# A change to a kernel

A Trainium2 kernel in raw Bass. Each change is traced through the code before it is run; then its result is given, and at the end why.

## The inputs

The reference program's inputs, by name, type and shape:

~~~text
r_dense: float32 [2048, 13]
r_sparse: int32 [2048, 26]
L0_rec_tables: float32 [26, 1250, 32]
L0_rec_lin_sparse_w: float32 [26, 1250]
L0_rec_lin_dense_w: float32 [13]
L0_rec_conv1_w: float32 [128, 676]
L0_rec_conv1_b: float32 [128]
L0_rec_conv2_w: float32 [128, 1664]
L0_rec_conv2_b: float32 [128]
L0_rec_cin_w: float32 [128, 1]
L0_rec_cin_b: float32 [1]
L0_rec_W1: float32 [845, 1024]
L0_rec_b1: float32 [1024]
L0_rec_W2: float32 [1024, 512]
L0_rec_b2: float32 [512]
L0_rec_W3: float32 [512, 256]
L0_rec_b3: float32 [256]
L0_rec_deep_w: float32 [256, 1]
L0_rec_deep_b: float32 [1]
L0_rec_bias: float32 [1]
~~~

## The kernel

This version passes the check below. Parts that the changes do not touch are left out, as marked.

~~~python
from contextlib import ExitStack
import numpy as np
import concourse.bass as bass
from concourse import mybir
F32 = mybir.dt.float32
F32R = mybir.dt.float32r
I32 = mybir.dt.int32
ALU = mybir.AluOpType
ACT = mybir.ActivationFunctionType
AX_X = mybir.AxisListType.X
P = 128
B, M, V, D, ND = 2048, 26, 1250, 32, 13
ROW = D + 1
TILES = B // P
STEP_D = 8
STEPS = D // STEP_D
Q = STEP_D // 2
COLS = STEP_D * P
CHUNK = 512
H = 64
PAIRS = M // 2
K1 = 3
NU = PAIRS + K1
F1N, F2N, F3N = 1024, 512, 256
KD = 7
DEEP_ROWS = M * ROW + ND
LAST_E = M * ROW - (KD - 1) * P
LAST_K = LAST_E + ND
GROUPS = B // CHUNK
QUARTER = P // 4
PAIR_ROWS = ((1, slice(QUARTER, 3 * QUARTER)), (0, slice(0, QUARTER)), (0, slice(3 * QUARTER, P)))
def second_of_pair(p):
    return int(QUARTER <= p < 3 * QUARTER)
ACCS = [(0, m) for m in range(F1N // P)] + [(1, m) for m in range(F2N // P)] + [(2, m) for m in range(F3N // P)]
LAYER_ROWS = (KD, F1N // P, F2N // P)
HIDDEN = (F1N + F2N) // P
assert len(ACCS) % 2 == 0
PER_GROUP = 16
ORDER = [0, 1, 2, 3, 8, 4, 5, 9, 6, 7, 10, 11, 12]
BY_PE = (3, 4, 6, 7, 9, 10)
assert sorted(ORDER) == list(range(PAIRS))
BY_DMA = tuple(n for n in range(PAIRS) if n not in BY_PE)
STEP_WORK = (
# ... lines 44 to 54 left out
LEFT = STEP_WORK[1][1]
SL_DEEP = 1
DEEP_PARTS = range(0, 3), range(3, 5), range(5, KD)
SLOTS = 3
PRO_FILLS = 6
DUMPS = 2
def step_fills(sl, ahead):
    fills = [use for kind, what in STEP_WORK if kind == "fill" for use in what]
    if ahead == 0 and sl == STEPS - 1:
        fills = [use for use in fills if not is_k(use)]
    if ahead == 0 or sl != SL_DEEP:
        fills = [use for use in fills if not is_d(use)]
    return fills
def is_k(use):
    return isinstance(use, tuple) and use[0] == "K"
def is_d(use):
    return isinstance(use, tuple) and use[0] == "D"
def is_product(use):
    return isinstance(use, int)
def group_of(n):
    return int(2 * ORDER[n] >= PER_GROUP)
assert all(group_of(BY_PE[i]) != group_of(BY_PE[i + 1]) for i in range(0, len(BY_PE), 2))
def fill_at(sl, use, ahead):
    return sum(len(step_fills(i, ahead)) for i in range(sl)) + step_fills(sl, ahead).index(use)
def before(place, ahead):
    past = [(-1, use) for use in step_fills(STEPS - 1, 1)]
    here = [(sl, use) for sl in range(STEPS) for use in step_fills(sl, ahead)]
    return (past + here)[len(past) + place - SLOTS]
TILE_FILLS = sum(len(step_fills(sl, 1)) for sl in range(STEPS))
assert TILE_FILLS % SLOTS == 0 and PRO_FILLS % SLOTS == 0
AHEAD = 6, 15, 23
assert AHEAD[-1] <= M
ROW_LOADS = 4
def feature_pairs():
    rows = [(k, p) for k in range(K1) for p in range(P)]
    pairs = {(0, h): (h, h) for h in range(M)}
    free = [r for r in rows if r not in pairs]
    for h in range(M):
        for m in range(h + 1, M):
            pairs[free.pop(0)] = (h, m)
    return pairs
def build(nc, table, sparse, dense_t, lin_dense, pair_a, pair_b, diag_a, diag_b, w2rows, conv1_b, conv2_b,
          cin_w, scalars, W1, b1, W2, b2, W3, b3, deep_w, select, low_rows, ident_f, out):
    with ExitStack() as ctx:
        def sb(name, shape, dt=F32):
            return ctx.enter_context(nc.sbuf_tensor(name, shape, dt))
        def pb(name, shape, dt=F32):
            return ctx.enter_context(nc.psum_tensor(name, shape, dt))
        def sem(name):
            return ctx.enter_context(nc.semaphore(name))
        deep_t = sb("deep_t", [P, KD, B])
# ... lines 106 to 122 left out
        IDX_N = TILES * M
        def at_start(n, first_col, pattern, **sizes):
            return sum2[:, first_col:first_col + n].rearrange(pattern, **sizes)
# ... lines 126 to 134 left out
        def sc(name, shape, dt=F32):
            return cin.enter_context(nc.sbuf_tensor(name, shape, dt))
        idx_all = sc("idx_all", [P, TILES, M], I32)
        idx_stage = sc("idx_stage", [P, M], I32)
        emb = sc("emb", [P, M, ROW])
        low_of = sc("low_of", [P, 1])
        x0_raw = [sc(f"x0_raw{i}", [P, CHUNK]) for i in range(2)]
        x0_high = sc("x0_high", [P, CHUNK], F32R)
        x0_less = sc("x0_less", [P, CHUNK])
        sel = sc("sel", [P, NU, P], F32R)
        w1s = sc("w1s", [P, K1, P])
        w2s = sc("w2s", [P, PAIRS, H])
        sq = [sc(f"sq{k}", [P, COLS]) for k in range(K1)]
        hp = [sc(f"hp{i}", [P, COLS]) for i in range(len(BY_PE))]
        xb = [sc(f"xb{i}", [P, COLS]) for i in range(len(BY_DMA))]
        x0t = [sc(f"x0t{i}", [P, CHUNK], F32R) for i in range(STEPS)]
        xk = [sc(f"xk{i}", [P, COLS]) for i in range(2)]
        r1 = sc("r1", [P, STEPS, CHUNK])
        r2 = sc("r2", [P, STEPS, CHUNK])
        cin.close()
        x_hi = sb("x_hi", [P, KD, CHUNK], F32R)
        x_lo = sb("x_lo", [P, KD, CHUNK], F32R)
# ... lines 157 to 163 left out
        bc = [pb(f"bc{i}", [P, COLS]) for i in range(SLOTS)]
        xn = pb("xn", [P, CHUNK])
        y2 = pb("y2", [P, CHUNK])
        x0_rows = nc.dram_tensor("x0_rows", (TILES, M * ROW, P), F32, kind="Internal").ap()
        idx_loaded = sem("idx_loaded")
        ident_loaded = sem("ident_loaded")
        sel_loaded = sem("sel_loaded")
        w1_loaded = sem("w1_loaded")
# ... lines 172 to 178 left out
        pads_cleared = sem("pads_cleared")
# ... lines 180 to 184 left out
        gathered = sem("gathered")
        lin_done = sem("lin_done")
        x0_loaded = [sem(f"x0_loaded{i}") for i in range(2)]
        x0_rounded = sem("x0_rounded")
        x0t_made = sem("x0t_made")
        deep_copied = sem("deep_copied")
        dumped = sem("dumped")
        spread = [sem(f"spread{i}") for i in range(len(BY_DMA))]
        filled = sem("filled")
# ... lines 194 to 200 left out
        r1_step = sem("r1_step")
        r2_step = sem("r2_step")
# ... lines 203 to 213 left out
        ALL_STEPS = TILES * STEPS
        def filled_by(t, sl, use, ahead):
            return t * TILE_FILLS + (PRO_FILLS + fill_at(sl, use, ahead) + 1)
        def slot_of(sl, use, ahead):
            return fill_at(sl, use, ahead) % SLOTS
        def squared_by(s, k):
            return s * K1 + (K1 + k + 1)
        def multiplied_by(s, n):
            return s * PAIRS + (n + 1)
        def contracted_by(s, n):
            return s * PAIRS + (n + 1)
        def k_contracted_by(s, c):
            return s * 2 + (2 + c + 1)
        def product(n):
            return hp[BY_PE.index(n)] if n in BY_PE else xb[BY_DMA.index(n)]
        GATHERED = 16 * M
        DEEP_N = len(DEEP_PARTS)
        FOLDS = 2
        SUMS = STEPS - 1 + FOLDS
        def over_tiles(eng, tile):
            tile(0, True, 2)
            with eng.Fori(1, TILES - 2) as t:
                tile(t, False, 2)
            tile(TILES - 2, False, 1)
            tile(TILES - 1, False, 0)
        N_ACC = len(ACCS)
        def over_groups(eng, group):
            group(0, True, False)
            with eng.Fori(1, GROUPS - 1) as g:
                group(g, False, False)
            group(GROUPS - 1, False, True)
        X_AFTER = {F1N // P + i: range(2 * i, min(2 * i + 2, KD)) for i in range(-(-KD // 2))}
        def x_tile(k):
            return slice(0, LAST_K if k == KD - 1 else P)
        def weights_by(g, a):
            return g * (16 * N_ACC // 2) + 16 * (a // 2 + 1)
        block = ctx.enter_context(nc.Block())
        IDENT_LOADED, SEL_LOADED, W1_LOADED, W2_LOADED, DEEP_LOADED, END_LOADED = 32, 32, 80, 48, 64, 112
        @block.sync
        def _(sp):
            sp.dma_start(raw_idx, sparse.rearrange("(t p) m -> p t m", p=P)).then_inc(idx_loaded, 16)
            sp.dma_start(idf[:, :], ident_f).then_inc(ident_loaded, 16)
            sp.dma_start(low_of[:, :], low_rows).then_inc(ident_loaded, 16)
            for i in range(2):
                half = slice(i * NU // 2, (i + 1) * NU // 2)
                sp.dma_start(hp[i][:, :].rearrange("p (u o) -> p u o", o=P), select[:, half, :]).then_inc(sel_loaded, 16)
            for dst, src in ((bias1[:, :], conv1_b.rearrange("(p o) -> p o", o=1)), (w1a, pair_a), (w1b, pair_b),
                             (da, diag_a), (db, diag_b)):
                sp.dma_start(dst, src).then_inc(w1_loaded, 16)
            sp.dma_start(w2s[:, :, :], w2rows).then_inc(w2_loaded, 16)
            for c in range(2):
                sp.dma_start(bias2[H * c:H * c + H, :], conv2_b[H:2 * H].rearrange("(p o) -> p o", o=1)).then_inc(w2_loaded, 16)
            for dst, src in ((deep_t[LAST_E:LAST_K, KD - 1, :], dense_t),
                             (bd1[:, :], b1), (bd2[:, :], b2), (bd3[:, :], b3)):
# ... lines 268 to 275 left out
            def load_weights(a):
                layer, m = ACCS[a]
                sp.dma_start(w_raw[a % 2][:, 0:LAYER_ROWS[layer], :], (W1, W2, W3)[layer][m]).then_inc(w_loaded[a % 2], 16)
            load_weights(0)
            def hold():
                sp.sem_inc(sp_held, 1)
            def dump(t):
                sp.wait_ge(deep_copied, t * DEEP_N + DEEP_N)
                hold()
                cols = bass.ds(t * P, P)
                sp.dma_start(x0_rows[bass.ds(t, 1), 0:(KD - 1) * P, :].rearrange("t (k p) b -> p (t k) b", p=P),
                             deep_t[:, 0:KD - 1, cols]).then_inc(dumped, 16)
                sp.dma_start(x0_rows[bass.ds(t, 1), (KD - 1) * P:M * ROW, :].rearrange("t p b -> p (t b)"),
                             deep_t[0:LAST_E, KD - 1, cols]).then_inc(dumped, 16)
            def await_dump(t):
                sp.wait_ge(dumped, t * (16 * DUMPS) + 16 * DUMPS)
                hold()
            def load_rows(t, sl):
                for c in range(2):
                    first = sl * STEP_D + c * Q
                    rows = x0_rows[bass.ds(t, 1), :, :].rearrange("t (m e) b -> (t m) e b", e=ROW)
                    src = rows[:, first:first + Q, :].rearrange("m d b -> m (d b)")
                    for half in range(2):
                        start = H * c + half
                        sp.dma_start(x0_raw[sl % 2][start:start + 2 * M:2, :], src).then_inc(x0_loaded[sl % 2], 16)
            def spread_by_dma(t, sl, i):
                for f, parts in PAIR_ROWS:
                    first = (2 * ORDER[BY_DMA[i]] + f) * ROW + sl * STEP_D
                    row = x0_rows[bass.ds(t, 1), first:first + STEP_D, :].rearrange("t d b -> t (d b)")
                    sp.dma_start(xb[i][parts, :], row.to_broadcast([parts.stop - parts.start, COLS])).then_inc(spread[i], 16)
            def tile(t, is_first, ahead):
                for sl in range(STEPS):
                    s = t * STEPS + sl
                    for i, n in enumerate(BY_DMA):
                        if not (is_first and sl == 0):
                            sp.wait_ge(contracted, contracted_by(s - 1, n))
                            hold()
                        spread_by_dma(t, sl, i)
                    if sl == SL_DEEP + 1 and ahead > 0:
                        await_dump(t + 1)
                    if sl < 2 or ahead > 0:
                        sp.wait_ge(x0t_made, s + 1)
                        hold()
                        load_rows(t + (sl + 2) // STEPS, (sl + 2) % STEPS)
                    if sl == SL_DEEP and ahead > 0:
                        dump(t + 1)
            dump(0)
            await_dump(0)
            sp.wait_ge(pads_cleared, 2)
            for sl in range(2):
                load_rows(0, sl)
            over_tiles(sp, tile)
            sp.wait_ge(contracted, ALL_STEPS * PAIRS)
            load_weights(1)
            def deep_group(g, is_first, is_last):
                for a in range(N_ACC):
                    if not (is_last and a + 2 >= N_ACC):
                        sp.wait_ge(w_low, g * N_ACC + (a + 1))
                        hold()
                        load_weights((a + 2) % N_ACC)
            over_groups(sp, deep_group)
            sp.wait_ge(row_ready, GROUPS)
            sp.dma_start(out.rearrange("(g n) -> g n", n=CHUNK),
                         orow[0:32 * (GROUPS - 1) + 1:32, :]).then_inc(stored, 16)
            sp.wait_ge(stored, 16)
        @block.gpsimd
        def _(pool):
            nc.gpsimd.iota(field_base, [[0, TILES], [V, M]], base=0, channel_multiplier=0).then_inc(iota_done, 1)
            for x in x0_raw:
                nc.gpsimd.memset(x[:, :], 0.0).then_inc(pads_cleared, 1)
            def hold():
                pool.sem_inc(pool_held, 1)
            def stage(t):
                hold()
                nc.gpsimd.tensor_copy(idx_stage[:, :], idx_all[:, bass.ds(t, 1), :].rearrange("p a m -> p (a m)")).then_inc(idx_staged, 1)
                pool.wait_ge(idx_staged, t + 1)
                hold()
            def gather(fields):
                for m in fields:
                    nc.gpsimd.indirect_dma_start(
                        out=emb[:, m, :], out_offset=None, in_=table,
                        in_offset=bass.IndirectOffsetOnAxis(ap=idx_stage[:, m:m + 1], axis=0)).then_inc(gathered, 16)
            def make_x0t(s, sl):
                pool.wait_ge(x0_rounded, s + 1)
                nc.gpsimd.tensor_tensor(x0t[sl][:, :], x0_high[:, :], x0_less[:, :], ALU.add).then_inc(x0t_made, 1)
            def add_up(t, sl, r, step, read, each, out_sum):
                s = t * STEPS + sl
                pool.wait_ge(read, s * each + each)
                if sl > 1:
                    pool.wait_ge(step, t * SUMS + (sl - 1))
                nc.gpsimd.tensor_tensor(r[:, 0, :], r[:, 0, :], r[:, sl, :], ALU.add).then_inc(step, 1)
                if sl == STEPS - 1:
                    pool.wait_ge(step, t * SUMS + (STEPS - 1))
                    nc.gpsimd.tensor_tensor(r[:, 0, 0:2 * P], r[:, 0, 0:2 * P], r[:, 0, 2 * P:4 * P], ALU.add).then_inc(step, 1)
                    pool.wait_ge(step, t * SUMS + STEPS)
                    nc.gpsimd.tensor_tensor(out_sum[:, bass.ds(t * P, P)], r[:, 0, 0:P], r[:, 0, P:2 * P], ALU.add).then_inc(step, 1)
            pool.wait_ge(idx_step, 4)
            stage(0)
            gather(range(M))
            def free_emb(t, dense_turned):
                pool.wait_ge(filled, dense_turned)
                pool.wait_ge(lin_done, t + 1)
                stage(t + 1)
            for sl in range(2):
                make_x0t(sl, sl)
            free_emb(0, DEEP_N)
            gather(range(AHEAD[2]))
            def tile(t, is_first, ahead):
                def next_x0t(sl):
                    s = t * STEPS + sl
                    if sl >= 2:
                        pool.wait_ge(filled, filled_by(t, sl - 2, BY_PE[-1], ahead))
                    elif not is_first:
                        pool.wait_ge(filled, filled_by(t - 1, sl + 2, BY_PE[-1], 1))
                    if sl < 2 or ahead > 0:
                        make_x0t(s + 2, (sl + 2) % STEPS)
                if ahead > 0:
                    gather(range(AHEAD[2], M))
                if not is_first:
                    add_up(t - 1, STEPS - 1, r2, r2_step, y2_read, 1, sum2)
                next_x0t(0)
                add_up(t, 1, r1, r1_step, xn_read, 2, sum1)
                next_x0t(1)
                if ahead > 1:
                    free_emb(t + 1, filled_by(t, SL_DEEP, ("D", DEEP_N - 1), ahead))
                    gather(range(AHEAD[0]))
                add_up(t, 2, r1, r1_step, xn_read, 2, sum1)
                add_up(t, 1, r2, r2_step, y2_read, 1, sum2)
                next_x0t(2)
                if ahead > 1:
                    gather(range(AHEAD[0], AHEAD[1]))
                add_up(t, 3, r1, r1_step, xn_read, 2, sum1)
                next_x0t(3)
                add_up(t, 2, r2, r2_step, y2_read, 1, sum2)
                if ahead > 1:
                    gather(range(AHEAD[1], AHEAD[2]))
# ... lines 412 to 414 left out
        def _(dve):
            dve.wait_ge(idx_loaded, 16)
            nc.vector.tensor_scalar(wrapped, raw_idx, 0.0, float(V), ALU.is_lt, ALU.mult).then_inc(idx_step, 1)
            dve.wait_ge(idx_step, 1)
            nc.vector.tensor_tensor(wrapped, wrapped, raw_idx, ALU.add).then_inc(idx_step, 1)
# ... lines 420 to 433 left out
            dve.wait_ge(w1_step, 5)
            nc.vector.tensor_scalar(w1s[0:M, 0, :], w1s[0:M, 0, :], 4.0, None, ALU.mult).then_inc(w1_step, 1)
            dve.wait_ge(w1_step, 6)
            nc.vector.tensor_tensor(w1s[0:M, 0, :], w1s[0:M, 0, :], diag, ALU.add).then_inc(w1_step, 1)
            dve.wait_ge(end_loaded, END_LOADED)
            nc.vector.tensor_reduce(bias_out[:, :], sc3[:, :], AX_X, ALU.add).then_inc(bias_summed, 1)
            def sum_linear(t):
                dve.wait_ge(gathered, t * GATHERED + GATHERED)
                nc.vector.tensor_reduce(lin_sum[:, bass.ds(t, 1)], emb[:, 0:M, D], AX_X, ALU.add).then_inc(lin_done, 1)
            sum_linear(0)
            def tile(t, is_first, ahead):
                for sl in range(STEPS):
                    s = t * STEPS + sl
                    start = is_first and sl == 0
                    for n in range(PAIRS):
                        if n == 0:
                            dve.wait_ge(xk_made, s * 2 + 2)
                        if n in BY_PE:
                            dve.wait_ge(filled, filled_by(t, sl, n, ahead))
                            if not start:
                                dve.wait_ge(contracted, contracted_by(s - 1, n))
                            x = bc[slot_of(sl, n, ahead)]
                        else:
                            i = BY_DMA.index(n)
                            dve.wait_ge(spread[i], s * (16 * len(PAIR_ROWS)) + 16 * len(PAIR_ROWS))
                            x = xb[i]
                        nc.vector.tensor_tensor(product(n)[:, :], x[:, :], xk[sl % 2][:, :], ALU.mult).then_inc(multiplied, 1)
                        if n == 3 and sl == SL_DEEP and ahead > 0:
                            sum_linear(t + 1)
            over_tiles(dve, tile)
            def lower_x(g, k):
                dve.wait_ge(x_high, g * KD + (k + 1))
                rows = x_tile(k)
                nc.vector.tensor_tensor(x_lo[rows, k, :], deep_t[rows, k, bass.ds(g * CHUNK, CHUNK)], x_hi[rows, k, :],
                                        ALU.subtract).then_inc(x_low, 1)
            def lower_w(g, a):
                dve.wait_ge(w_high, g * N_ACC + (a + 1))
                ks = slice(0, LAYER_ROWS[ACCS[a % N_ACC][0]])
                nc.vector.tensor_tensor(w_lo[a % 2][:, ks, :], w_raw[a % 2][:, ks, :], w_hi[a % 2][:, ks, :],
                                        ALU.subtract).then_inc(w_low, 1)
# ... lines 474 to 490 left out
        def _(pe):
            def turn_deep(slot, ks):
                rows = emb[:, :, :].rearrange("p m e -> p (m e)")
                for at, k in enumerate(ks):
                    n = min(P, M * ROW - k * P)
                    last = nc.tensor.transpose(bc[slot][0:n, at * P:(at + 1) * P], rows[:, k * P:k * P + n], idf[:, :])
                last.then_inc(filled, 1)
            def spread_pair(n, slot, x):
                for c in range(2):
                    first = H * c + (H // 2) * group_of(n)
                    rows = slice(first, first + H // 2)
                    last = nc.tensor.matmul(bc[slot][:, c * CHUNK:(c + 1) * CHUNK], sel[rows, ORDER[n], :], x[rows, :],
                                            start=True, stop=True)
                last.then_inc(filled, 1)
            def spread_sum(k, slot, x):
                for c in range(2):
                    rows = slice(H * c, H * c + H)
                    last = nc.tensor.matmul(bc[slot][:, c * CHUNK:(c + 1) * CHUNK], sel[rows, PAIRS + k, :], x[rows, :],
                                            start=True, stop=True)
                last.then_inc(filled, 1)
            def contract_k(c):
                cols = slice(c * CHUNK, (c + 1) * CHUNK)
                for k in range(K1):
                    last = nc.tensor.matmul(xn[:, :], w1s[:, k, :], sq[k][:, cols], start=(k == 0), stop=(k == K1 - 1))
                last.then_inc(k_contracted, 1)
# ... lines 516 to 521 left out
            def slot_free(t, sl, use, is_first, ahead):
# ... lines 523 to 528 left out
                if is_product(held):
                    pe.wait_ge(multiplied, multiplied_by(s, held))
                elif is_k(held):
                    pe.wait_ge(squared, squared_by(s, held[1]))
                else:
                    pe.wait_ge(deep_copied, t * DEEP_N + (DEEP_N + held[1] + 1))
            def fill(t, sl, use, ahead):
                slot = slot_of(sl, use, ahead)
                s = t * STEPS + sl
                if is_product(use):
                    spread_pair(use, slot, x0t[sl])
                elif is_k(use):
                    if use[1] == 0:
                        pe.wait_ge(x0t_made, s + 2)
                    spread_sum(use[1], slot, x0t[(sl + 1) % STEPS])
                else:
                    if use[1] == 0:
                        pe.wait_ge(gathered, t * GATHERED + 2 * GATHERED)
                    turn_deep(slot, DEEP_PARTS[use[1]])
            pe.wait_ge(ident_loaded, IDENT_LOADED)
            pe.wait_ge(gathered, GATHERED)
            for i, ks in enumerate(DEEP_PARTS):
                turn_deep(i, ks)
            pe.wait_ge(sel_rounded, 2)
            pe.wait_ge(x0t_made, 1)
            for k in range(K1):
                pe.wait_ge(deep_copied, k + 1)
                spread_sum(k, k, x0t[0])
            pe.wait_ge(w1_step, 7)
            pe.wait_ge(squared, K1)
            contract_k(0)
            pe.wait_ge(xn_read, 1)
            contract_k(1)
            pe.wait_ge(w2_loaded, W2_LOADED)
            pe.wait_ge(deep_loaded, DEEP_LOADED)
            def tile(t, is_first, ahead):
                for sl in range(STEPS):
                    s = t * STEPS + sl
                    start = is_first and sl == 0
                    final = ahead == 0 and sl == STEPS - 1
                    there = step_fills(sl, ahead)
                    for kind, what in STEP_WORK:
                        if kind == "fill":
                            uses = [use for use in what if use in there]
                            for use in uses:
                                if is_product(use):
                                    slot_free(t, sl, use, is_first, ahead)
                            for use in uses:
                                if not is_product(use):
                                    slot_free(t, sl, use, is_first, ahead)
                                fill(t, sl, use, ahead)
                        elif kind == "of_last" and not start:
                            for n in what:
                                pe.wait_ge(multiplied, multiplied_by(s - 1, n))
                                contract(n)
                        elif kind == "of_this":
                            if what[0] == 0 and not start:
                                pe.wait_ge(y2_read, s)
                            for n in what:
                                pe.wait_ge(multiplied, multiplied_by(s, n))
                                contract(n)
                        elif kind == "first" and not final:
                            if what == 0:
                                pe.wait_ge(squared, squared_by(s, K1 - 1))
                            pe.wait_ge(xn_read, s * 2 + (2 + what))
                            contract_k(what)
                    if final:
                        for n in LEFT:
                            pe.wait_ge(multiplied, multiplied_by(s, n))
                            contract(n)
# ... lines 599 to 643 left out
        def _(act):
            act.wait_ge(sel_loaded, SEL_LOADED)
            for i in range(2):
                half = slice(i * NU // 2, (i + 1) * NU // 2)
                nc.scalar.activation(sel[:, half, :], hp[i][:, :].rearrange("p (u o) -> p u o", o=P), ACT.Copy).then_inc(sel_rounded, 1)
            act.wait_ge(w1_loaded, W1_LOADED)
            nc.scalar.activation(xk[0][:, 0:1], bias1[:, :], ACT.Sigmoid)
            def round_x0(t, sl, is_first=False):
                s = t * STEPS + sl
                act.wait_ge(x0_loaded[sl % 2], (t * (STEPS // 2) + (sl // 2 + 1)) * (16 * ROW_LOADS))
                if not is_first:
                    act.wait_ge(x0t_made, s)
                nc.scalar.activation(x0_high[:, :], x0_raw[sl % 2][:, :], ACT.Copy)
                nc.scalar.activation(x0_less[:, :], x0_raw[sl % 2][:, :], ACT.Copy, scale=low_of[:, :]).then_inc(x0_rounded, 1)
            def copy_deep(slot, t, ks, at):
                cols = bass.ds(t * P, P)
                src = bc[slot][:, at * P:(at + len(ks)) * P].rearrange("p (k b) -> p k b", b=P)
                return nc.scalar.activation(deep_t[:, ks[0]:ks[-1] + 1, cols], src, ACT.Copy)
            def copy_deep_last(slot, t, at):
                cols = bass.ds(t * P, P)
                nc.scalar.activation(deep_t[0:LAST_E, KD - 1, cols], bc[slot][0:LAST_E, at * P:(at + 1) * P],
                                     ACT.Copy).then_inc(deep_copied, 1)
            def turned_deep(slot, t, part):
                ks = DEEP_PARTS[part]
                if part < DEEP_N - 1:
                    copy_deep(slot, t, ks, 0).then_inc(deep_copied, 1)
                else:
                    copy_deep(slot, t, ks[:-1], 0)
                    copy_deep_last(slot, t, len(ks) - 1)
            def square(k, slot):
                nc.scalar.activation(sq[k][:, :], bc[slot][:, :], ACT.Square).then_inc(squared, 1)
            def read_xn(slot, sl, c):
                cols = slice(c * CHUNK, (c + 1) * CHUNK)
                nc.scalar.activation(xk[slot][0:H, cols], xn[0:H, :], ACT.Sigmoid, bias=bias1[0:H, :])
                nc.scalar.activation(xk[slot][H:P, cols], xn[0:H, :], ACT.Sigmoid, bias=bias1[0:H, :]).then_inc(xk_made, 1)
                nc.scalar.activation(r1[H * c:H * c + H, sl, :], xn[H:P, :], ACT.Sigmoid, bias=bias1[H:P, :]).then_inc(xn_read, 1)
            def read_y2(s, sl):
                act.wait_ge(contracted, s * PAIRS + PAIRS)
                nc.scalar.activation(r2[:, sl, :], y2[:, :], ACT.Sigmoid, bias=bias2[:, :]).then_inc(y2_read, 1)
            act.wait_ge(ident_loaded, IDENT_LOADED)
            act.wait_ge(w1_step, 7)
            for i in range(DEEP_N):
                act.wait_ge(filled, i + 1)
                turned_deep(i, 0, i)
            round_x0(0, 0, True)
            round_x0(0, 1)
            for k in range(K1):
                act.wait_ge(filled, 3 + k + 1)
                square(k, k)
            for c in range(2):
                act.wait_ge(k_contracted, c + 1)
                read_xn(0, 0, c)
            act.wait_ge(w2_loaded, W2_LOADED)
            def tile(t, is_first, ahead):
                for sl in range(STEPS):
                    s = t * STEPS + sl
                    start = is_first and sl == 0
                    there = step_fills(sl, ahead)
                    for kind, what in STEP_WORK:
                        if kind == "fill":
                            for use in what:
                                if is_k(use) and use in there:
                                    act.wait_ge(filled, filled_by(t, sl, use, ahead))
                                    act.wait_ge(k_contracted, k_contracted_by(s - 1, 1))
                                    square(use[1], slot_of(sl, use, ahead))
                                if is_d(use) and use in there:
                                    act.wait_ge(filled, filled_by(t, sl, use, ahead))
                                    turned_deep(slot_of(sl, use, ahead), t + 1, use[1])
                        elif kind == "of_last" and not start:
                            if sl == 1 and not is_first:
                                act.wait_ge(r2_step, t * SUMS)
                            read_y2(s - 1, (sl - 1) % STEPS)
                        elif kind == "first" and ("K", 0) in there:
                            act.wait_ge(k_contracted, k_contracted_by(s, what))
                            if what == 0:
                                act.wait_ge(multiplied, s * PAIRS + 1)
                                if sl == STEPS - 1:
                                    act.wait_ge(r1_step, (t + 1) * SUMS)
                            read_xn((sl + 1) % 2, (sl + 1) % STEPS, what)
                            if what == 0 and (sl < 2 or ahead > 0):
                                round_x0(t + (sl + 2) // STEPS, (sl + 2) % STEPS)
            over_tiles(act, tile)
            def upper_x(g, k):
                rows = x_tile(k)
                nc.scalar.activation(x_hi[rows, k, :], deep_t[rows, k, bass.ds(g * CHUNK, CHUNK)],
                                     ACT.Copy).then_inc(x_high, 1)
            def upper_w(g, a):
                act.wait_ge(w_loaded[a % 2], weights_by(g, a))
                ks = slice(0, LAYER_ROWS[ACCS[a % N_ACC][0]])
                nc.scalar.activation(w_hi[a % 2][:, ks, :], w_raw[a % 2][:, ks, :], ACT.Copy).then_inc(w_high, 1)
# ... lines 734 to 767 left out
def kernel(r_dense, r_sparse, L0_rec_tables, L0_rec_lin_sparse_w, L0_rec_lin_dense_w, L0_rec_conv1_w,
# ... lines 769 to 779 left out
    select = np.zeros((2, 2, PER_GROUP, 2, NU, P), np.float32)
    for (k, p), (h, m) in feature_pairs().items():
        row_a[p, k] = h * M + m
        if m != h:
            row_b[p, k] = m * M + h
        for field in (h, m):
            select[:, field // PER_GROUP, field % PER_GROUP, :, PAIRS + k, p] = (1, -1)
    for j in range(PAIRS):
        for p in range(P):
            field = 2 * j + second_of_pair(p)
            select[:, field // PER_GROUP, field % PER_GROUP, :, j, p] = (1, -1)
    by_field = conv1.reshape(P, M, M)
    by_pair = f(L0_rec_conv2_w)[H:].reshape(H, H, PAIRS, 2)
    w2 = np.stack([by_pair[:, p % H, :, second_of_pair(p)].T for p in range(P)])
# ... lines 794 to 796 left out
    def by_tile(w):
        return w.reshape(-1, P, w.shape[1] // P, P).transpose(2, 1, 0, 3)
    ins = {
# ... lines 800 to 804 left out
        "scalars": np.tile(np.concatenate([f(L0_rec_cin_b), f(L0_rec_deep_b), f(L0_rec_bias)]), (P, 1)),
        "W1": by_tile(deep1), "b1": f(L0_rec_b1).reshape(-1, P).T, "W2": by_tile(f(L0_rec_W2)), "b2": f(L0_rec_b2).reshape(-1, P).T, "W3": by_tile(f(L0_rec_W3)),
        "b3": f(L0_rec_b3).reshape(-1, P).T, "deep_w": f(L0_rec_deep_w).reshape(-1, P).T,
        "select": select.reshape(P, NU, P), "low_rows": np.tile(np.float32([[0], [-1]]), (P // 2, 1)),
        "ident_f": np.eye(P, dtype=np.float32),
    }
    nc = _bacc.Bacc("TRN2", target_bir_lowering=False, num_devices=1)
    arrays, args = {}, []
    for name, a in ins.items():
        a = np.ascontiguousarray(a)
        arrays[name] = a
        args.append(nc.dram_tensor(name, a.shape, _mybir.dt.from_np(a.dtype), kind="ExternalInput").ap())
    args.append(nc.dram_tensor("result", (B,), _mybir.dt.float32, kind="ExternalOutput").ap())
# ... lines 818 to 821 left out
~~~

## The check

Each version is built for the chip and then run in the instruction-level simulator with its race detector on. The run must end, and the outputs must be finite and agree with the reference within bounds. A version can fail by a data race, a semaphore race, a deadlock, NaN or inf, wrong values, a read of memory that it has not written, or a refusal by the build. The simulator fills memory that was never written with NaN and refuses most reads of bytes that still belong to an earlier tile.

## Change 1, to the kernel above

~~~diff
--- before.py
+++ after.py
@@ -82,7 +82,7 @@
     return (past + here)[len(past) + place - SLOTS]
 TILE_FILLS = sum(len(step_fills(sl, 1)) for sl in range(STEPS))
 assert TILE_FILLS % SLOTS == 0 and PRO_FILLS % SLOTS == 0
-AHEAD = 6, 15, 23
+AHEAD = 8, 16, 23
 assert AHEAD[-1] <= M
 ROW_LOADS = 4
 def feature_pairs():
@@ -94,7 +94,7 @@
             pairs[free.pop(0)] = (h, m)
     return pairs
 def build(nc, table, sparse, dense_t, lin_dense, pair_a, pair_b, diag_a, diag_b, w2rows, conv1_b, conv2_b,
-          cin_w, scalars, W1, b1, W2, b2, W3, b3, deep_w, select, low_rows, ident_f, out):
+          cin_w, scalars, W1, b1, W2, b2, W3, b3, deep_w, select, ident_f, out):
     with ExitStack() as ctx:
         def sb(name, shape, dt=F32):
             return ctx.enter_context(nc.sbuf_tensor(name, shape, dt))
@@ -137,10 +137,7 @@
         idx_all = sc("idx_all", [P, TILES, M], I32)
         idx_stage = sc("idx_stage", [P, M], I32)
         emb = sc("emb", [P, M, ROW])
-        low_of = sc("low_of", [P, 1])
-        x0_raw = [sc(f"x0_raw{i}", [P, CHUNK]) for i in range(2)]
-        x0_high = sc("x0_high", [P, CHUNK], F32R)
-        x0_less = sc("x0_less", [P, CHUNK])
+        deep_halves = sc("deep_halves", [P, 2, KD, P], F32R)
         sel = sc("sel", [P, NU, P], F32R)
         w1s = sc("w1s", [P, K1, P])
         w2s = sc("w2s", [P, PAIRS, H])
@@ -149,8 +146,8 @@
         xb = [sc(f"xb{i}", [P, COLS]) for i in range(len(BY_DMA))]
         x0t = [sc(f"x0t{i}", [P, CHUNK], F32R) for i in range(STEPS)]
         xk = [sc(f"xk{i}", [P, COLS]) for i in range(2)]
-        r1 = sc("r1", [P, STEPS, CHUNK])
-        r2 = sc("r2", [P, STEPS, CHUNK])
+        r1 = sc("r1", [P, STEPS + 1, CHUNK])
+        r2 = sc("r2", [P, STEPS + 1, CHUNK])
         cin.close()
         x_hi = sb("x_hi", [P, KD, CHUNK], F32R)
         x_lo = sb("x_lo", [P, KD, CHUNK], F32R)
@@ -165,6 +162,7 @@
         xn = pb("xn", [P, CHUNK])
         y2 = pb("y2", [P, CHUNK])
         x0_rows = nc.dram_tensor("x0_rows", (TILES, M * ROW, P), F32, kind="Internal").ap()
+        x0_halves = nc.dram_tensor("x0_halves", (TILES, 2, M * ROW, P), F32, kind="Internal").ap()
         idx_loaded = sem("idx_loaded")
         ident_loaded = sem("ident_loaded")
         sel_loaded = sem("sel_loaded")
@@ -185,8 +183,9 @@
         gathered = sem("gathered")
         lin_done = sem("lin_done")
         x0_loaded = [sem(f"x0_loaded{i}") for i in range(2)]
-        x0_rounded = sem("x0_rounded")
-        x0t_made = sem("x0t_made")
+        deep_rounded = sem("deep_rounded")
+        deep_lowered = sem("deep_lowered")
+        halves_dumped = sem("halves_dumped")
         deep_copied = sem("deep_copied")
         dumped = sem("dumped")
         spread = [sem(f"spread{i}") for i in range(len(BY_DMA))]
@@ -248,12 +247,11 @@
         def weights_by(g, a):
             return g * (16 * N_ACC // 2) + 16 * (a // 2 + 1)
         block = ctx.enter_context(nc.Block())
-        IDENT_LOADED, SEL_LOADED, W1_LOADED, W2_LOADED, DEEP_LOADED, END_LOADED = 32, 32, 80, 48, 64, 112
+        IDENT_LOADED, SEL_LOADED, W1_LOADED, W2_LOADED, DEEP_LOADED, END_LOADED = 16, 32, 80, 48, 64, 112
         @block.sync
         def _(sp):
             sp.dma_start(raw_idx, sparse.rearrange("(t p) m -> p t m", p=P)).then_inc(idx_loaded, 16)
             sp.dma_start(idf[:, :], ident_f).then_inc(ident_loaded, 16)
-            sp.dma_start(low_of[:, :], low_rows).then_inc(ident_loaded, 16)
             for i in range(2):
                 half = slice(i * NU // 2, (i + 1) * NU // 2)
                 sp.dma_start(hp[i][:, :].rearrange("p (u o) -> p u o", o=P), select[:, half, :]).then_inc(sel_loaded, 16)
@@ -290,14 +288,25 @@
             def await_dump(t):
                 sp.wait_ge(dumped, t * (16 * DUMPS) + 16 * DUMPS)
                 hold()
+            def dump_halves(t):
+                sp.wait_ge(deep_lowered, t * 2 + 2)
+                hold()
+                for i in range(2):
+                    sp.dma_start(x0_halves[bass.ds(t, 1), i, 0:(KD - 1) * P, :].rearrange("t (k p) b -> p (t k) b", p=P),
+                                 deep_halves[:, i, 0:KD - 1, :].bitcast(F32)).then_inc(halves_dumped, 16)
+                    sp.dma_start(x0_halves[bass.ds(t, 1), i, (KD - 1) * P:M * ROW, :].rearrange("t p b -> p (t b)"),
+                                 deep_halves[0:LAST_E, i, KD - 1, :].bitcast(F32)).then_inc(halves_dumped, 16)
+            def await_halves(t):
+                sp.wait_ge(halves_dumped, t * (32 * DUMPS) + 32 * DUMPS)
+                hold()
             def load_rows(t, sl):
-                for c in range(2):
-                    first = sl * STEP_D + c * Q
-                    rows = x0_rows[bass.ds(t, 1), :, :].rearrange("t (m e) b -> (t m) e b", e=ROW)
-                    src = rows[:, first:first + Q, :].rearrange("m d b -> m (d b)")
-                    for half in range(2):
+                for half in range(2):
+                    rows = x0_halves[bass.ds(t, 1), half, :, :].rearrange("t (m e) b -> (t m) e b", e=ROW)
+                    for c in range(2):
+                        first = sl * STEP_D + c * Q
                         start = H * c + half
-                        sp.dma_start(x0_raw[sl % 2][start:start + 2 * M:2, :], src).then_inc(x0_loaded[sl % 2], 16)
+                        sp.dma_start(x0t[sl][start:start + 2 * M:2, :].bitcast(F32),
+                                     rows[:, first:first + Q, :].rearrange("m d b -> m (d b)")).then_inc(x0_loaded[sl % 2], 16)
             def spread_by_dma(t, sl, i):
                 for f, parts in PAIR_ROWS:
                     first = (2 * ORDER[BY_DMA[i]] + f) * ROW + sl * STEP_D
@@ -311,19 +320,23 @@
                             sp.wait_ge(contracted, contracted_by(s - 1, n))
                             hold()
                         spread_by_dma(t, sl, i)
-                    if sl == SL_DEEP + 1 and ahead > 0:
-                        await_dump(t + 1)
-                    if sl < 2 or ahead > 0:
-                        sp.wait_ge(x0t_made, s + 1)
-                        hold()
-                        load_rows(t + (sl + 2) // STEPS, (sl + 2) % STEPS)
+                        if i == 2 and sl == SL_DEEP + 1 and ahead > 0:
+                            dump_halves(t + 1)
+                        if i == 3 and sl == SL_DEEP + 1 and ahead > 0:
+                            await_halves(t + 1)
+                        if i == 3 and (sl < 2 or ahead > 0):
+                            load_rows(t + (sl + 2) // STEPS, (sl + 2) % STEPS)
                     if sl == SL_DEEP and ahead > 0:
                         dump(t + 1)
+                if ahead > 0:
+                    await_dump(t + 1)
+            dump_halves(0)
             dump(0)
-            await_dump(0)
-            sp.wait_ge(pads_cleared, 2)
+            sp.wait_ge(pads_cleared, STEPS)
+            await_halves(0)
             for sl in range(2):
                 load_rows(0, sl)
+            await_dump(0)
             over_tiles(sp, tile)
             sp.wait_ge(contracted, ALL_STEPS * PAIRS)
             load_weights(1)
@@ -341,8 +354,8 @@
         @block.gpsimd
         def _(pool):
             nc.gpsimd.iota(field_base, [[0, TILES], [V, M]], base=0, channel_multiplier=0).then_inc(iota_done, 1)
-            for x in x0_raw:
-                nc.gpsimd.memset(x[:, :], 0.0).then_inc(pads_cleared, 1)
+            for x in x0t:
+                nc.gpsimd.memset(x[:, :].bitcast(F32), 0.0).then_inc(pads_cleared, 1)
             def hold():
                 pool.sem_inc(pool_held, 1)
             def stage(t):
@@ -355,20 +368,18 @@
                     nc.gpsimd.indirect_dma_start(
                         out=emb[:, m, :], out_offset=None, in_=table,
                         in_offset=bass.IndirectOffsetOnAxis(ap=idx_stage[:, m:m + 1], axis=0)).then_inc(gathered, 16)
-            def make_x0t(s, sl):
-                pool.wait_ge(x0_rounded, s + 1)
-                nc.gpsimd.tensor_tensor(x0t[sl][:, :], x0_high[:, :], x0_less[:, :], ALU.add).then_inc(x0t_made, 1)
             def add_up(t, sl, r, step, read, each, out_sum):
                 s = t * STEPS + sl
+                total = r[:, STEPS, :]
                 pool.wait_ge(read, s * each + each)
                 if sl > 1:
                     pool.wait_ge(step, t * SUMS + (sl - 1))
-                nc.gpsimd.tensor_tensor(r[:, 0, :], r[:, 0, :], r[:, sl, :], ALU.add).then_inc(step, 1)
+                nc.gpsimd.tensor_tensor(total, r[:, 0, :] if sl == 1 else total, r[:, sl, :], ALU.add).then_inc(step, 1)
                 if sl == STEPS - 1:
                     pool.wait_ge(step, t * SUMS + (STEPS - 1))
-                    nc.gpsimd.tensor_tensor(r[:, 0, 0:2 * P], r[:, 0, 0:2 * P], r[:, 0, 2 * P:4 * P], ALU.add).then_inc(step, 1)
+                    nc.gpsimd.tensor_tensor(total[:, 0:2 * P], total[:, 0:2 * P], total[:, 2 * P:4 * P], ALU.add).then_inc(step, 1)
                     pool.wait_ge(step, t * SUMS + STEPS)
-                    nc.gpsimd.tensor_tensor(out_sum[:, bass.ds(t * P, P)], r[:, 0, 0:P], r[:, 0, P:2 * P], ALU.add).then_inc(step, 1)
+                    nc.gpsimd.tensor_tensor(out_sum[:, bass.ds(t * P, P)], total[:, 0:P], total[:, P:2 * P], ALU.add).then_inc(step, 1)
             pool.wait_ge(idx_step, 4)
             stage(0)
             gather(range(M))
@@ -376,36 +387,22 @@
                 pool.wait_ge(filled, dense_turned)
                 pool.wait_ge(lin_done, t + 1)
                 stage(t + 1)
-            for sl in range(2):
-                make_x0t(sl, sl)
             free_emb(0, DEEP_N)
             gather(range(AHEAD[2]))
             def tile(t, is_first, ahead):
-                def next_x0t(sl):
-                    s = t * STEPS + sl
-                    if sl >= 2:
-                        pool.wait_ge(filled, filled_by(t, sl - 2, BY_PE[-1], ahead))
-                    elif not is_first:
-                        pool.wait_ge(filled, filled_by(t - 1, sl + 2, BY_PE[-1], 1))
-                    if sl < 2 or ahead > 0:
-                        make_x0t(s + 2, (sl + 2) % STEPS)
                 if ahead > 0:
                     gather(range(AHEAD[2], M))
                 if not is_first:
                     add_up(t - 1, STEPS - 1, r2, r2_step, y2_read, 1, sum2)
-                next_x0t(0)
                 add_up(t, 1, r1, r1_step, xn_read, 2, sum1)
-                next_x0t(1)
                 if ahead > 1:
                     free_emb(t + 1, filled_by(t, SL_DEEP, ("D", DEEP_N - 1), ahead))
                     gather(range(AHEAD[0]))
                 add_up(t, 2, r1, r1_step, xn_read, 2, sum1)
                 add_up(t, 1, r2, r2_step, y2_read, 1, sum2)
-                next_x0t(2)
                 if ahead > 1:
                     gather(range(AHEAD[0], AHEAD[1]))
                 add_up(t, 3, r1, r1_step, xn_read, 2, sum1)
-                next_x0t(3)
                 add_up(t, 2, r2, r2_step, y2_read, 1, sum2)
                 if ahead > 1:
                     gather(range(AHEAD[1], AHEAD[2]))
@@ -441,6 +438,12 @@
                 dve.wait_ge(gathered, t * GATHERED + GATHERED)
                 nc.vector.tensor_reduce(lin_sum[:, bass.ds(t, 1)], emb[:, 0:M, D], AX_X, ALU.add).then_inc(lin_done, 1)
             sum_linear(0)
+            def lower_deep(t):
+                dve.wait_ge(deep_rounded, t * DEEP_N + DEEP_N)
+                for rows, ks in ((slice(0, P), slice(0, KD - 1)), (slice(0, LAST_E), slice(KD - 1, KD))):
+                    nc.vector.tensor_tensor(deep_halves[rows, 1, ks, :], deep_t[rows, ks, bass.ds(t * P, P)],
+                                            deep_halves[rows, 0, ks, :], ALU.subtract).then_inc(deep_lowered, 1)
+            lower_deep(0)
             def tile(t, is_first, ahead):
                 for sl in range(STEPS):
                     s = t * STEPS + sl
@@ -460,6 +463,9 @@
                         nc.vector.tensor_tensor(product(n)[:, :], x[:, :], xk[sl % 2][:, :], ALU.mult).then_inc(multiplied, 1)
                         if n == 3 and sl == SL_DEEP and ahead > 0:
                             sum_linear(t + 1)
+                        if n == 7 and sl == SL_DEEP and ahead > 0:
+                            dve.wait_ge(halves_dumped, t * (32 * DUMPS) + 32 * DUMPS)
+                            lower_deep(t + 1)
             over_tiles(dve, tile)
             def lower_x(g, k):
                 dve.wait_ge(x_high, g * KD + (k + 1))
@@ -531,7 +537,7 @@
                 elif is_k(held):
                     pe.wait_ge(squared, squared_by(s, held[1]))
                 else:
-                    pe.wait_ge(deep_copied, t * DEEP_N + (DEEP_N + held[1] + 1))
+                    pe.wait_ge(deep_rounded, t * DEEP_N + (DEEP_N + held[1] + 1))
             def fill(t, sl, use, ahead):
                 slot = slot_of(sl, use, ahead)
                 s = t * STEPS + sl
@@ -539,7 +545,7 @@
                     spread_pair(use, slot, x0t[sl])
                 elif is_k(use):
                     if use[1] == 0:
-                        pe.wait_ge(x0t_made, s + 2)
+                        pe.wait_ge(x0_loaded[(sl + 1) % 2], (t * (STEPS // 2) + ((sl + 1) // 2 + 1)) * (16 * ROW_LOADS))
                     spread_sum(use[1], slot, x0t[(sl + 1) % STEPS])
                 else:
                     if use[1] == 0:
@@ -550,9 +556,9 @@
             for i, ks in enumerate(DEEP_PARTS):
                 turn_deep(i, ks)
             pe.wait_ge(sel_rounded, 2)
-            pe.wait_ge(x0t_made, 1)
+            pe.wait_ge(x0_loaded[0], 16 * ROW_LOADS)
             for k in range(K1):
-                pe.wait_ge(deep_copied, k + 1)
+                pe.wait_ge(deep_rounded, k + 1)
                 spread_sum(k, k, x0t[0])
             pe.wait_ge(w1_step, 7)
             pe.wait_ge(squared, K1)
@@ -648,28 +654,23 @@
                 nc.scalar.activation(sel[:, half, :], hp[i][:, :].rearrange("p (u o) -> p u o", o=P), ACT.Copy).then_inc(sel_rounded, 1)
             act.wait_ge(w1_loaded, W1_LOADED)
             nc.scalar.activation(xk[0][:, 0:1], bias1[:, :], ACT.Sigmoid)
-            def round_x0(t, sl, is_first=False):
-                s = t * STEPS + sl
-                act.wait_ge(x0_loaded[sl % 2], (t * (STEPS // 2) + (sl // 2 + 1)) * (16 * ROW_LOADS))
-                if not is_first:
-                    act.wait_ge(x0t_made, s)
-                nc.scalar.activation(x0_high[:, :], x0_raw[sl % 2][:, :], ACT.Copy)
-                nc.scalar.activation(x0_less[:, :], x0_raw[sl % 2][:, :], ACT.Copy, scale=low_of[:, :]).then_inc(x0_rounded, 1)
-            def copy_deep(slot, t, ks, at):
+            def turned_deep(slot, t, part, is_first=False):
+                ks = DEEP_PARTS[part]
                 cols = bass.ds(t * P, P)
-                src = bc[slot][:, at * P:(at + len(ks)) * P].rearrange("p (k b) -> p k b", b=P)
-                return nc.scalar.activation(deep_t[:, ks[0]:ks[-1] + 1, cols], src, ACT.Copy)
-            def copy_deep_last(slot, t, at):
-                cols = bass.ds(t * P, P)
-                nc.scalar.activation(deep_t[0:LAST_E, KD - 1, cols], bc[slot][0:LAST_E, at * P:(at + 1) * P],
-                                     ACT.Copy).then_inc(deep_copied, 1)
-            def turned_deep(slot, t, part):
-                ks = DEEP_PARTS[part]
-                if part < DEEP_N - 1:
-                    copy_deep(slot, t, ks, 0).then_inc(deep_copied, 1)
-                else:
-                    copy_deep(slot, t, ks[:-1], 0)
-                    copy_deep_last(slot, t, len(ks) - 1)
+                whole = len(ks) if ks[-1] < KD - 1 else len(ks) - 1
+                pieces = [(slice(0, P), ks[0], ks[0] + whole, 0)]
+                if whole < len(ks):
+                    pieces.append((slice(0, LAST_E), KD - 1, KD, whole * P))
+                for rows, k, k_end, at in pieces:
+                    src = bc[slot][rows, at:at + (k_end - k) * P].rearrange("p (k b) -> p k b", b=P)
+                    last = nc.scalar.activation(deep_t[rows, k:k_end, cols], src, ACT.Copy)
+                last.then_inc(deep_copied, 1)
+                if part == 0 and not is_first:
+                    act.wait_ge(halves_dumped, t * (32 * DUMPS))
+                for rows, k, k_end, at in pieces:
+                    src = bc[slot][rows, at:at + (k_end - k) * P].rearrange("p (k b) -> p k b", b=P)
+                    last = nc.scalar.activation(deep_halves[rows, 0, k:k_end, :], src, ACT.Copy)
+                last.then_inc(deep_rounded, 1)
             def square(k, slot):
                 nc.scalar.activation(sq[k][:, :], bc[slot][:, :], ACT.Square).then_inc(squared, 1)
             def read_xn(slot, sl, c):
@@ -684,9 +685,7 @@
             act.wait_ge(w1_step, 7)
             for i in range(DEEP_N):
                 act.wait_ge(filled, i + 1)
-                turned_deep(i, 0, i)
-            round_x0(0, 0, True)
-            round_x0(0, 1)
+                turned_deep(i, 0, i, True)
             for k in range(K1):
                 act.wait_ge(filled, 3 + k + 1)
                 square(k, k)
@@ -711,17 +710,19 @@
                                     turned_deep(slot_of(sl, use, ahead), t + 1, use[1])
                         elif kind == "of_last" and not start:
                             if sl == 1 and not is_first:
-                                act.wait_ge(r2_step, t * SUMS)
+                                act.wait_ge(r2_step, t * SUMS - (SUMS - 1))
+                            if sl == STEPS - 1 and not is_first:
+                                act.wait_ge(r2_step, t * SUMS - (SUMS - (STEPS - 1)))
                             read_y2(s - 1, (sl - 1) % STEPS)
                         elif kind == "first" and ("K", 0) in there:
                             act.wait_ge(k_contracted, k_contracted_by(s, what))
                             if what == 0:
                                 act.wait_ge(multiplied, s * PAIRS + 1)
                                 if sl == STEPS - 1:
-                                    act.wait_ge(r1_step, (t + 1) * SUMS)
+                                    act.wait_ge(r1_step, t * SUMS + 1)
+                                if sl == 1 and not is_first:
+                                    act.wait_ge(r1_step, t * SUMS - (SUMS - (STEPS - 1)))
                             read_xn((sl + 1) % 2, (sl + 1) % STEPS, what)
-                            if what == 0 and (sl < 2 or ahead > 0):
-                                round_x0(t + (sl + 2) // STEPS, (sl + 2) % STEPS)
             over_tiles(act, tile)
             def upper_x(g, k):
                 rows = x_tile(k)
@@ -783,11 +784,11 @@
         if m != h:
             row_b[p, k] = m * M + h
         for field in (h, m):
-            select[:, field // PER_GROUP, field % PER_GROUP, :, PAIRS + k, p] = (1, -1)
+            select[:, field // PER_GROUP, field % PER_GROUP, :, PAIRS + k, p] = 1
     for j in range(PAIRS):
         for p in range(P):
             field = 2 * j + second_of_pair(p)
-            select[:, field // PER_GROUP, field % PER_GROUP, :, j, p] = (1, -1)
+            select[:, field // PER_GROUP, field % PER_GROUP, :, j, p] = 1
     by_field = conv1.reshape(P, M, M)
     by_pair = f(L0_rec_conv2_w)[H:].reshape(H, H, PAIRS, 2)
     w2 = np.stack([by_pair[:, p % H, :, second_of_pair(p)].T for p in range(P)])
@@ -805,8 +806,7 @@
         "scalars": np.tile(np.concatenate([f(L0_rec_cin_b), f(L0_rec_deep_b), f(L0_rec_bias)]), (P, 1)),
         "W1": by_tile(deep1), "b1": f(L0_rec_b1).reshape(-1, P).T, "W2": by_tile(f(L0_rec_W2)), "b2": f(L0_rec_b2).reshape(-1, P).T, "W3": by_tile(f(L0_rec_W3)),
         "b3": f(L0_rec_b3).reshape(-1, P).T, "deep_w": f(L0_rec_deep_w).reshape(-1, P).T,
-        "select": select.reshape(P, NU, P), "low_rows": np.tile(np.float32([[0], [-1]]), (P // 2, 1)),
-        "ident_f": np.eye(P, dtype=np.float32),
+        "select": select.reshape(P, NU, P), "ident_f": np.eye(P, dtype=np.float32),
     }
     nc = _bacc.Bacc("TRN2", target_bir_lowering=False, num_devices=1)
     arrays, args = {}, []
~~~

### Trace

1. Hunks in order.
- `AHEAD` becomes 8, 16, 23. `low_rows` and `low_of` go.
- `x0_raw`, `x0_high`, `x0_less` go; `deep_halves` [P,2,7,128] F32R comes. `r1` and `r2` gain a fifth row block.
- DRAM `x0_halves` is new. Semaphores `x0_rounded`, `x0t_made` go; `deep_rounded`, `deep_lowered`, `halves_dumped` come. `IDENT_LOADED` is 16.
- SP: `dump_halves`, `await_halves`; `load_rows` writes `x0t[sl]` directly; the waits on `x0t_made` go.
- Pool: memsets on four `x0t`; `make_x0t` and `next_x0t` go; sums go to `r[:, STEPS, :]`.
- DVE: `lower_deep`. PE: waits on `deep_rounded` and `x0_loaded`. ACT: `turned_deep` also writes the high halves; `r1_step`/`r2_step` waits are loosened.
- Host: `select` holds 1 in both half rows.

2. Arithmetic. High goes to even rows and low to odd rows, and both select rows are 1, so the matmul sums high + low. Formerly the odd row was high minus x with weight -1, which gives the same sum. `start` is 0, 1, 64, 65 with `start:start+52:2`, 26 partitions each, the last index 115. Rows 52..63 and 116..127 stay zero from the memset, and SP waits `pads_cleared` for 4, the number of memsets. Values close.

3. Small constants. `ident_loaded` now has one DMA, hence 16. `AHEAD` ranges 0:8, 8:16, 16:23, 23:26 still cover 26 fields once; `GATHERED` stays 416 per tile.

4. Space. `deep_halves` takes 7168 bytes and the sums 4096; 8192 bytes plus `low_of` leave. Growth is about 3 KiB. Several allocations are in the lines left out, so no total can be formed.

5. `deep_halves` over tiles. ACT for tile T waits `halves_dumped >= 64T`, and the dumps of tiles 0..T-1 give exactly 64T (four DMAs of 16). Only then is half 0 rewritten. DVE in tile t waits 64t+64 before `lower_deep(t + 1)`, the same count. `lower_deep(T)` waits `deep_rounded >= 3T+3`, two increments per tile give `deep_lowered` 2T+2, which `dump_halves(T)` awaits. ACT is strict FIFO, so `deep_rounded` also follows the earlier `deep_t` copies. No two dumps of halves overlap, since the next tile's writers wait for the last dump.

6. Could the DVE wait at n == 7 of step 1 make a cycle with the D fills? The D fills need slots held by earlier fills; their place stands in `STEP_WORK`, which is left out. The printed lines show no cycle. SP reaches `dump_halves(t + 1)` at i == 2 of step 2, after its own spreads for step 1, so DVE is not starved before n == 7 by it.

7. `r1`/`r2` rows. SUMS is 5. At sl = 3 ACT rewrites `r1[:, 0]` after `r1_step >= 5t+1`, the first add of tile t, its only reader. At sl = 1 the wait is 5t-2 = 5(t-1)+3, so the three adds over rows 1..3 of the last tile are done; that covers row 2 now and row 3 at sl = 2. Row 1 at sl = 0 is covered by the previous tile's 5(t-1)+1. For `r2` the wait at sl = 1 is 5(t-1)+1 and at sl = 3 is 5(t-1)+3. These close. `total` is touched by Pool alone; each dependent read has a `step` wait. The last read of one tile and the first write of the next have none of their own, but Pool waits between them for a later add of its own to the other sum's `total`.

8. `x0t` reuse. `load_rows` for step s+2 overwrites the buffer last read by the product fills of step s-2. At i == 3, `BY_DMA` is (0,1,2,5,8,11,12), so SP has waited `contracted_by(s - 1, 5)`. That contraction needs products of step s-1, which follow all products of step s-2, hence its fills. For s = 0 and 1 the buffers 2 and 3 hold only memset zeros. The overwrite itself is ordered.

9. The removed waits. `sp.wait_ge(x0t_made, s + 1)` did a second job: it proved that the loads of step s had landed and been consumed before the loads of step s+2, on the same semaphore `x0_loaded[sl % 2]`, were issued. Does something replace it?

10. First trip on SP. Prologue: `await_halves(0)`, then `load_rows(0, 0)` puts four DMAs on `x0_loaded[0]` (total 64) and `load_rows(0, 1)` four on `x0_loaded[1]`. `await_dump(0)` waits only `dumped`. In `tile(0, True, 2)`, sl = 0, the wait is guarded by `if not (is_first and sl == 0)`, so no `contracted` wait runs. Spreads i = 0..3 are issued, then `if i == 3 and (sl < 2 or ahead > 0)` is true and `load_rows(0, 2)` puts four more DMAs on `x0_loaded[0]`.

11. So eight DMAs, 128 counts, may be in flight on `x0_loaded[0]`. PE waits `pe.wait_ge(x0_loaded[0], 16 * ROW_LOADS)`, which is 64. Does anything on SP's path follow from that wait first? `dumped`, `halves_dumped` and `pads_cleared` all come from before the loads or from unrelated transfers. Nothing does.

12. Does issuing on one queue order them? The Trainium skill's page "DMA: Bandwidth & Descriptors" says that completion is not FIFO per issuing engine, and that two in-flight DMAs sharing a semaphore let early engine completions of the later one fill the count. Thus 64 can be met partly by `load_rows(0, 2)` while a row of `x0t[0]` is still missing. PE would then read `x0t[0]` in `spread_sum(k, k, x0t[0])`. The finding holds on the printed code, with no loop value left open.

13. Later trips. `load_rows` for step 3 waits `contracted_by(0, 5)`; whether the K fill wait of step 0 precedes that contraction depends on `STEP_WORK`, left out. In steady state the threshold (2t + (sl+1)//2 + 1)·64 is right: t = 0, sl = 3 gives 192 after loads (0,0), (0,2), (1,0).

14. Operands. `x0t` and `deep_halves` pass through DMA as F32 bitcasts on both sides, so no cast is asked of SP. The bytes were rounded by ACT and DVE writes in F32R. Whether the builder insists on an F32R producer is not shown. Pool memset and the 4-byte views in SBUF are legal.

15. Weighing. The unguarded first `load_rows(0, 2)` shares a semaphore with `load_rows(0, 0)` and a wait for 64 stands on it; this occurs at the very start on every build. A data race on `x0t[0]` is its consequence, yet the fault sits in the count. The unseen places of the D fills and the F32R check are smaller risks. The forecast is a semaphore race on `x0_loaded[0]`.

Verdict before the run: it fails with a semaphore race (chance of passing: 13 in 100).

### Result

The version failed with a semaphore race.

~~~text
SemaphoreRace: SP (I-111) increments semaphore 120:x0_loaded0 from 64 to 80 and is not ordered after PE (I-2927)'s wait for it >= 64, which can be met by SP (I-89) (incremented it to 16), SP (I-90) (incremented it to 32), SP (I-91) (incremented it to 48), SP (I-92) (incremented it to 64) and also by SP (I-90) (incremented it to 32), SP (I-91) (incremented it to 48), SP (I-92) (incremented it to 64) and this update: on hardware the wait may pass after either.
~~~

## Trying a fix

Steps 10 to 12 found this: SP I-89 to I-92 are the four DMAs of `load_rows(0, 0)`, I-111 the first of `load_rows(0, 2)`, and PE I-2927 waits for 64. SP must await step `s`'s loads before issuing those of `s + 2`, at every step.

~~~diff
--- before.py
+++ after.py
@@ -326,4 +326,6 @@
                             await_halves(t + 1)
                         if i == 3 and (sl < 2 or ahead > 0):
+                            sp.wait_ge(x0_loaded[sl % 2], (t * (STEPS // 2) + (sl // 2 + 1)) * (16 * ROW_LOADS))
+                            hold()
                             load_rows(t + (sl + 2) // STEPS, (sl + 2) % STEPS)
                     if sl == SL_DEEP and ahead > 0:
~~~

Each later increment of `x0_loaded` now follows the increments that PE's wait counts, so 64 can only mean the first four loads. The thresholds 64, 64, 128, 128 in the first tile match the loads already issued, and SP waits only for its own transfers, so no cycle arises. The remaining risk is a second fault that the first hid, above all a deadlock between the D fills and DVE's wait at `n == 7`, whose places are left out. Chance of passing: 82 in 100.

The patched version passed the check.

The run confirms the cure: SP's own wait puts every later increment after those that PE counts; the patched version was not run on a chip. "At every step" claims more than the message shows: it names the first trip alone, and the need on later trips rests on `STEP_WORK`, left out. An order after PE's wait would also do. The patch gives up having two batches of one parity in flight; direct loads into `x0t` stay.

## Why change 1 failed

An increment that a wait did not count is safe once it is ordered after that wait or after the increments it counted. The checker's message and the Trainium skill's page "DMA: Bandwidth & Descriptors" both carry the danger of a shared count. Before the change, `sp.wait_ge(x0t_made, s + 1)` protected these loads, since `x0t_made` followed `x0_rounded` and ACT's wait on the load. A chip could read `x0t[0]` before all rows land.

The trace in hindsight. The forecast was right, and steps 10 to 12 decided it. Steps 6 and 13 rested on `STEP_WORK`, which is left out, and step 8 on `contract`, also left out. The pass of the patched version settles for the checker the doubts about a cycle through the D fills, the F32R bitcasts of step 14 and the space sum of step 4. It leaves open step 13's question of whether the change alone ordered the load for step 3, because the patch adds a wait there too.

To carry over. When a change removes a stage between a DMA load and its consumer, check that each later batch on the same semaphore is still issued only after the wait on the earlier batch, or after that batch has landed, above all in the first trip where a guard skips the loop's waits.
